# A change to a kernel

A Trainium2 kernel in raw Bass. Each change is traced through the code before it is run; then its result is given, and at the end why.

## The inputs

From the reference program:

~~~python
kernel_name = 'mk_audio_tower_d1_tok_audfeat2048_r4_b63ad5'
~~~

The reference program's inputs, by name, type and shape:

~~~text
x: float32 [128, 375, 64]
L0_tok_W: float32 [1024, 512]
L0_tok_b: float32 [512]
L0_tok_g1: float32 [1024]
L0_tok_b1: float32 [1024]
L0_tok_g2: float32 [512]
L0_tok_b2: float32 [512]
L0_attn_Wq: float32 [512, 16, 128]
L0_attn_Wk: float32 [512, 4, 128]
L0_attn_Wv: float32 [512, 4, 128]
L0_attn_Wo: float32 [2048, 512]
L0_ffn_gate_w: float32 [512, 8]
L0_ffn_w1: float32 [8, 512, 448]
L0_ffn_w2: float32 [8, 448, 512]
L0_ffn_w3: float32 [8, 512, 448]
L0_ffn_sw1: float32 [512, 448]
L0_ffn_sw2: float32 [448, 512]
L0_ffn_sw3: float32 [512, 448]
L0_ffn_expert_bias: float32 [8]
~~~

## The kernel

This version passes the check below. Parts that the changes do not touch are left out, as marked.

~~~python
from contextlib import ExitStack
import numpy as np
import concourse.bass as bass
from concourse import mybir
ALU = mybir.AluOpType
ACT = mybir.ActivationFunctionType
AX = mybir.AxisListType
F32 = mybir.dt.float32
F32R = mybir.dt.float32r
U32 = mybir.dt.uint32
P = 128
BATCH, FRAMES, FEAT, TIN = 128, 375, 64, 16
NPATCH = FRAMES // TIN
IN_DIM = TIN * FEAT
DIM = 512
TOK = BATCH * NPATCH
WSEQ = 16
WT = WSEQ * NPATCH
WIN = TOK // WT
ROWS = [128, 128, WT - 256]
TPW = len(ROWS)
KC = DIM // P
XC = IN_DIM // P
EPS_TOK = 1e-6
EPS_LN = 1e-5
def pieces(j):
    out, n, end = [], 128 * j, 128 * j + ROWS[j]
# ... lines 28 to 36 left out
def rows_of(i):
    return ROWS[i % TPW]
# ... lines 39 to 59 left out
def tokenise(nc, x, W, b, g1, b1, g2, b2, ident, h_sb, normed_t):
    with ExitStack() as ctx:
        def sb(name, shape, dt=F32):
            return ctx.enter_context(nc.sbuf_tensor(name, shape, dt))
        def sem(name):
            return ctx.enter_context(nc.semaphore(name))
# ... lines 66 to 90 left out
        xt_ps = ctx.enter_context(nc.psum_tensor("xt_ps", [P, 4, KC, P], F32))
        acc = ctx.enter_context(nc.psum_tensor("acc", [P, 2, DIM], F32))
        ht_ps = ctx.enter_context(nc.psum_tensor("ht_ps", [P, 2, KC, P], F32))
# ... lines 94 to 104 left out
        var_ready = [sem(f"var_ready{i}") for i in range(3)]
# ... lines 106 to 151 left out
        def _(pool):
# ... lines 153 to 159 left out
            for c in range(XC):
                pool.tensor_scalar(b1_wide[:, c, :], zeros[:], b1_col[:, c:c + 1], None, ALU.add)\
                    .then_inc(b1_spread, 1)
            def power(n, at):
                i, R, N = at[1] % 3, rows_of(at[1]), number(at)
                col = slice(i, i + 1)
                pool.wait_ge(mv_done[n], N + 1)
                pool.tensor_tensor(ve[n][0:R, col], mv[n][0:R, i, 1:2], eps[0:R, n:n + 1], ALU.add)\
                    .then_inc(var_ready[n], 1)
# ... lines 169 to 171 left out
                pool.wait_ge(var_ready[n], N + 1)
# ... lines 173 to 180 left out
            def store(at):
                (u, i), j = at, at[1] % TPW
                pool.wait_ge(ht_lo_done, number(at) + 1)
                pool.dma_start(normed_t[u * 2 + i // TPW, :, :, :, 128 * j:128 * j + ROWS[j]],
                             ht[:, i % 3, :, :, 0:ROWS[j]].bitcast(F32)).then_inc(ht_stored[i % 3], 16)
# ... lines 186 to 193 left out
        def _(act):
# ... lines 195 to 205 left out
            def patches_high(at):
# ... lines 207 to 209 left out
                for half in range(2):
                    act.wait_ge(xt_done, 2 * number(at) + half + 1)
                    act.copy(xt_hi[:, i % 2, half * KC:half * KC + KC, 0:R],
                             xt_ps[:, 2 * (i % 2) + half, :, 0:R]).then_inc(xt_hi_done, 1)
            def h_high(at):
# ... lines 215 to 218 left out
                act.copy(ht[:, i % 3, 0, :, 0:R], ht_ps[:, i % 2, :, 0:R]).then_inc(ht_hi_done, 1)
# ... lines 220 to 236 left out
        def _(pe):
            pe.wait_ge(b1_spread, XC)
            for c in range(XC):
                pe.wait_ge(w_in[c], 16)
                mm = pe.matmul(acc[:, 0, :], b1_wide[:, c, :], w_raw[:, c, :], start=c == 0, stop=c == XC - 1)
            mm.then_inc(bias_mm, 1)
            def patches_t(at):
                i, R = at[1], rows_of(at[1])
                pe.wait_ge(xhat_ready, number(at) + 1)
                for half in range(2):
                    if not first(at, 2):
                        pe.wait_ge(xt_lo_done, 2 * (number(at) - 2) + half + 1)
                    for c in range(KC):
                        k = half * KC + c
                        mm = pe.transpose(xt_ps[:, 2 * (i % 2) + half, c, 0:R],
                                          xin[0:R, i % 3, k * P:k * P + P], ident[0:R, 0:R])
                    mm.then_inc(xt_done, 1)
            def project(at):
# ... lines 255 to 260 left out
                for c in range(XC):
                    if first(at, 1):
                        pe.wait_ge(w_ready, c + 1)
                    for lhs, rhs in ((xt_hi, w_hi), (xt_lo, w_hi), (xt_hi, w_lo)):
                        mm = pe.matmul(acc[0:R, i % 2, :], lhs[:, i % 2, c, 0:R], rhs[:, c, :],
                                       start=c == 0 and lhs is xt_hi and rhs is w_hi,
                                       stop=c == XC - 1 and rhs is w_lo)
                mm.then_inc(acc_done, 1)
            def h_t(at):
# ... lines 270 to 273 left out
                for c in range(KC):
                    mm = pe.transpose(ht_ps[:, i % 2, c, 0:R], norm3[0:R, i % 2, c * P:c * P + P],
                                      ident[0:R, 0:R])
                mm.then_inc(ht_done, 1)
# ... lines 278 to 286 left out
        def _(dve):
            def weights_low():
# ... lines 289 to 293 left out
                dve.tensor_tensor(bias_row[:], acc[:, 0, :], bias_row[:], ALU.add).then_inc(bias_ready, 1)
# ... lines 295 to 306 left out
            def step(u, i):
# ... lines 308 to 311 left out
                if at := back(u, i, XHAT + 1):
                    k, R = at[1] % 2, rows_of(at[1])
                    for half in range(2):
                        dve.wait_ge(xt_hi_done, 2 * number(at) + half + 1)
                        chunks = slice(half * KC, half * KC + KC)
# ... lines 317 to 320 left out
                if at := projected:
                    k, R = at[1] % 2, rows_of(at[1])
                    dve.wait_ge(acc_done, number(at) + 1)
                    dve.tensor_tensor(proj[0:R, k, :], acc[0:R, k, :], bias_row[0:R, :], ALU.add)\
# ... lines 325 to 340 left out
                if at := to_h:
                    k, s, R = at[1] % 2, at[1] % 3, rows_of(at[1])
                    dve.wait_ge(centred, number(at) + 1)
                    dve.scalar_tensor_tensor(h_sb[0:R, number(at), :], proj[0:R, k, :], rstd[1][0:R, s:s + 1],
                                             b2_row[0:R, :], ALU.mult, ALU.add).then_inc(h_ready, 1)
# ... lines 346 to 355 left out
HEADS, KV_HEADS, HD = 16, 4, 128
REP = HEADS // KV_HEADS
GSEQ = 4
GT = GSEQ * NPATCH
GPW = WSEQ // GSEQ
QW = REP * HD
WCOLS = QW + 2 * HD + DIM
WPART = WCOLS // 2
EPS_QK = 1e-6
MASKED = -16384.0
BF16 = mybir.dt.bfloat16
TURNS = KV_HEADS * WIN // 2
TURNS_HEAD = WIN // 2
def attend(nc, Wq, Wk, Wv, Wo, ident, h_sb, normed_t):
    with ExitStack() as ctx:
        def sb(name, shape, dt=F32):
            return ctx.enter_context(nc.sbuf_tensor(name, shape, dt))
        def sem(name):
            return ctx.enter_context(nc.semaphore(name))
        w_raw = sb("aw_raw", [P, WPART])
        w_hi = sb("aw_hi", [P, 2, KC, WCOLS], F32R)
        w_lo = sb("aw_lo", [P, 2, KC, WCOLS], F32R)
        hn = sb("hn", [P, 2, 2, KC, WT], F32R)
        scratch = sb("scratch", [P, 2 * WPART])
        squares = scratch[:, 0:QW]
        rden = scratch[:, QW:QW + REP * GT]
        o_norm = scratch[:, QW + REP * GT:QW + 2 * REP * GT]
        normed = sb("normed", [P, 2, QW])
        ssq = sb("ssq", [P, 4, REP])
        var = sb("var", [P, 4, REP])
        rs = sb("rs", [P, 4, REP])
        minus_half = sb("aminus_half", [P, REP])
        q_t = sb("q_t", [P, 2, REP, WT], F32R)
        k_t = sb("k_t", [P, 2, WT], F32R)
        v = sb("v", [GT, 2, GPW, HD], F32R)
        e = sb("e", [GT, 2, REP * GT])
        p_hi = sb("p_hi", [GT, 2, REP * GT], F32R)
        p_lo = sb("p_lo", [GT, 2, REP * GT], F32R)
# ... lines 394 to 401 stand in the diff
        o_ps = ctx.enter_context(nc.psum_tensor("o_ps", [P, DIM], F32))
        den_ps = ctx.enter_context(nc.psum_tensor("den_ps", [P, DIM], F32))
        consts = sem("aconsts")
        mask_steps = sem("mask_steps")
        first_in = [sem(f"afirst_in{c}") for c in range(4)]
        w_in = sem("aw_in")
        w_hi_done = sem("aw_hi_done")
        w_lo_done = sem("aw_lo_done")
# ... lines 410 to 416 stand in the diff
        turned = sem("turned")
        turned_hi = sem("turned_hi")
        turned_lo = sem("turned_lo")
        v_hi_done = sem("v_hi_done")
        v_lo_done = sem("v_lo_done")
        scores_done = sem("scores_done")
        exp_done = sem("exp_done")
        p_hi_done = sem("p_hi_done")
        p_lo_done = sem("p_lo_done")
# ... lines 426 to 433 stand in the diff
        out_done = sem("out_done")
        h_added = sem("h_added")
        first_raw = [w_raw[:], normed[:].rearrange("p a n -> p (a n)")[:, 0:WPART], scratch[:, 0:WPART],
                     scratch[:, WPART:2 * WPART]]
        RAWS = len(first_raw)
        FIRST_PARTS = [(c, half) for half in range(2) for c in range(KC)]
        K = 1
        TILE_AT = [0, None, 1, 2]
        def count(at):
            return at[0] * 2 + at[1]
        def first_step(at, n=1):
            return isinstance(at[0], int) and count(at) < n
        def steps(eng, step):
            def both(u, i):
                step(earlier(u, i, 0, TURNS, 2), earlier(u, i, 1, TURNS, 2))
            run_steps(eng, TURNS, 2, 1, both)
        def slot(at):
            return at[0] // TURNS_HEAD % 2
        def part_source(head, c, half):
            rows = bass.ds(c * P, P)
            if half == 0:
                return [(0, Wq[rows, bass.ds(head * REP, REP), :].rearrange("p h d -> p (h d)"), QW),
                        (QW, Wk[rows, bass.ds(head, 1), :].rearrange("p h d -> p (h d)"), HD)]
            return [(0, Wv[rows, bass.ds(head, 1), :].rearrange("p h d -> p (h d)"), HD),
                    (HD, Wo[bass.ds((head * REP + c) * P, P), :], DIM)]
        def next_part(at):
            u, i = at
            return (u // TURNS_HEAD + 1) % 2, u % TURNS_HEAD, slice(i * WPART, i * WPART + WPART)
        block = ctx.enter_context(nc.Block())
        @block.sync
        def _(sp):
            def load_hn(at):
                u, i = at
                if not first_step(at, 2):
# ... lines 468 to 476 left out
            def load_part(head, c, half):
                for col, src, n in part_source(head, c, half):
                    sp.dma_start(w_raw[:, col:col + n], src).then_inc(w_in, 16)
            def step(front, rear):
                if front:
                    if not first_step(front):
# ... lines 483 to 488 left out
        def _(pool):
            pool.memset(minus_half[:], -0.5).then_inc(consts, 1)
            pool.memset(ones[:].bitcast(F32), 1.0).then_inc(consts, 1)
            pool.tensor_copy(ident_b[:], ident[0:GT, 0:GT]).then_inc(consts, 1)
            pool.memset(mask[:], 0.0).then_inc(mask_steps, 1)
            for j in range(GSEQ):
                part = mask[:, :, j * NPATCH:j * NPATCH + NPATCH]
                for side, (base, sign) in enumerate(((-j * NPATCH, 1), (j * NPATCH + NPATCH - 1, -1))):
                    pool.wait_ge(mask_steps, 1 + 2 * j + side)
                    pool.affine_select(out=part, in_=part, compare_op=ALU.is_ge, fill=MASKED, base=base,
                                       pattern=[[0, REP], [0, NPATCH]], channel_multiplier=sign)\
                        .then_inc(mask_steps, 1)
            pool.wait_ge(consts, 3)
            def step(front, rear):
                if front:
                    for s in range(4):
                        R = GT if s == K else ROWS[TILE_AT[s]]
                        pool.wait_ge(var_ready, 4 * count(front) + s + 1)
                        pool.tensor_tensor(rs[0:R, s, :], var[0:R, s, :], minus_half[0:R, :], ALU.pow)\
                            .then_inc(rs_ready, 1)
            steps(pool, step)
        @block.scalar
        def _(act):
            for n, (c, half) in enumerate(FIRST_PARTS):
                cols = slice(half * WPART, half * WPART + WPART)
                act.wait_ge(first_in[n % RAWS], 32 * (n // RAWS + 1))
                act.copy(w_hi[:, 0, c, cols], first_raw[n % RAWS]).then_inc(w_hi_done, 1)
            def step(front, rear):
                f, r = front and count(front), rear and count(rear)
                def exponent(g):
                    act.wait_ge(scores_done, 4 * r + g + 1)
                    if g >= 2 or not first_step(rear):
                        act.wait_ge(p_lo_done, 4 * r + g - 1)
                    act.activation(e[:, g % 2, :], turn_ps[0:GT, g % 2, 0:REP * GT], ACT.Exp,
                                   scale=float(HD) ** -0.5).then_inc(exp_done, 1)
                    if g >= 2 or not first_step(rear):
                        act.wait_ge(pv_done, 4 * r + g - 1)
                    act.wait_ge(exp_done, 4 * r + g + 1)
# ... lines 527 to 553 stand in the diff
                        act.wait_ge(out_done, TPW * r)
                    act.copy(o_t[:, 0, :, g * GT:g * GT + GT], o_norm[:].rearrange("p (h t) -> p h t", h=REP))\
                        .then_inc(o_hi_done, 1)
                def turned_high(s):
                    act.wait_ge(turned, 4 * f + s + 1)
                    if rear:
                        act.wait_ge(scores_done, 4 * r + 4)
                    if s == K:
                        act.copy(k_t[:, 0, :], turn_ps[:, s % 2, 0:WT]).then_inc(turned_hi, 1)
                    else:
                        j, R = TILE_AT[s], ROWS[TILE_AT[s]]
                        act.copy(q_t[:, 0, :, j * P:j * P + R],
                                 turn_ps[:, s % 2, 0:REP * R].rearrange("p (h t) -> p h t", h=REP))\
                            .then_inc(turned_hi, 1)
                if rear:
                    exponent(0)
                    exponent(1)
                if front:
# ... lines 572 to 592 stand in the diff
                    values_high()
                    for s in range(1, 4):
                        turned_high(s)
                    into, c, cols = next_part(front)
                    act.wait_ge(w_in, 32 * (f + 1))
                    if rear:
                        act.wait_ge(out_done, TPW * (r + 1))
                    act.copy(w_hi[:, bass.ds(into, 1), bass.ds(c, 1), cols].rearrange("p a b n -> p (a b n)"), w_raw[:])\
                        .then_inc(w_hi_done, 1)
            steps(act, step)
        @block.tensor
        def _(pe):
            pe.wait_ge(mask_steps, 1 + 2 * GSEQ)
            pe.wait_ge(consts, 3)
            def products(out, pairs, start, stop):
                for n, (lhs, rhs) in enumerate(pairs):
                    mm = pe.matmul(out, lhs, rhs, start=start and n == 0, stop=stop and n == len(pairs) - 1)
                return mm
            def weights(at, c, cols):
                return [w[:, bass.ds(slot(at), 1), c, cols].rearrange("p a n -> p (a n)") for w in (w_hi, w_lo)]
            def step(front, rear):
                f, r = front and count(front), rear and count(rear)
                def query(j, chunks=range(KC)):
                    i, R = front[1], ROWS[j]
                    if j == 0:
                        pe.wait_ge(hn_in[i], 16 * (front[0] + 1))
                        if not first_step(front):
                            pe.wait_ge(w_lo_done, 2 * KC + (front[0] // TURNS_HEAD) * WIN)
                    if j < 2 and rear and not first_step(rear):
                        pe.wait_ge(h_added, TPW * (r - 1) + 2 + j)
                    if j == 2:
                        pe.wait_ge(normalised, 4 * f + 1)
                    for c in chunks:
                        if j == 0 and first_step(front):
                            pe.wait_ge(w_lo_done, c + 1)
                        hi, lo = (hn[:, i, k, c, j * P:j * P + R] for k in range(2))
                        w, wl = weights(front, c, slice(0, QW))
                        mm = products(proj_ps[0:R, j % 2, :], ((hi, w), (lo, w), (hi, wl)), c == 0, c == KC - 1)
                    if KC - 1 in chunks:
                        mm.then_inc(raw_done, 1)
                def keys_values(g, chunks=range(KC)):
                    i = front[1]
                    if g == 0 and 0 in chunks and rear:
                        pe.wait_ge(v_lo_done, f)
                        pe.wait_ge(normalised, 4 * (f - 1) + K + 1)
                    if g == 0 and first_step(front):
                        pe.wait_ge(w_lo_done, 2 * KC)
                    for c in chunks:
                        hi, lo = (hn[:, i, k, c, g * GT:g * GT + GT] for k in range(2))
                        w, wl = weights(front, c, slice(QW, QW + 2 * HD))
                        mm = products(kv_ps[0:GT, g, :], ((hi, w), (lo, w), (hi, wl)), c == 0, c == KC - 1)
                    if g == GPW - 1:
                        mm.then_inc(raw_done, 1)
                def turn(s):
                    R = GT if s == K else ROWS[TILE_AT[s]]
                    pe.wait_ge(normalised, 4 * f + s + 1)
                    if s < 2 and rear:
                        pe.wait_ge(exp_done, 4 * r + 3 + s)
                    if s >= 2:
                        pe.wait_ge(turned_lo, 4 * f + s - 1)
                    for n in range(REP):
                        mm = pe.transpose(turn_ps[:, s % 2, n * R:n * R + R], normed[0:R, s % 2, n * HD:n * HD + HD],
                                          ident[0:R, 0:R])
                    mm.then_inc(turned, 1)
                def scores(g):
                    if g == 0:
                        pe.wait_ge(turned_lo, 4 * r + 4)
                    if g >= 2:
                        pe.wait_ge(exp_done, 4 * r + g - 1)
                    out = turn_ps[0:GT, g % 2, 0:REP * GT]
                    pe.matmul(out, ident_b[:], mask[:].rearrange("p h t -> p (h t)"), start=True, stop=False)
                    k_hi, k_lo = (k_t[:, k, g * GT:g * GT + GT] for k in range(2))
                    q_hi, q_lo = (q_t[:, k, :, g * GT:g * GT + GT] for k in range(2))
                    products(out, ((k_hi, q_hi), (k_lo, q_hi), (k_hi, q_lo)), False, True).then_inc(scores_done, 1)
                def attended(g):
                    pe.wait_ge(p_lo_done, 4 * r + g + 1)
                    if g == 0:
                        pe.wait_ge(v_lo_done, r + 1)
# ... lines 671 to 689 stand in the diff
                        pe.wait_ge(o_lo_done, 4 * r + 4)
                    if j < 2 and front:
                        pe.wait_ge(normalised, 4 * f + 3 + j)
                    elif j < 2:
                        pe.wait_ge(h_added, TPW * r)
                    else:
                        pe.wait_ge(h_added, TPW * r + 1)
                    for c in range(REP):
                        hi, lo = (o_t[:, k, c, j * P:j * P + R] for k in range(2))
                        w, wl = weights(rear, c, slice(QW + 2 * HD, WCOLS))
                        mm = products(proj_ps[0:R, (j + 1) % 2, :], ((hi, w), (lo, w), (hi, wl)), c == 0, c == REP - 1)
                    mm.then_inc(out_done, 1)
                if rear:
                    scores(0)
                    scores(1)
                if front:
                    query(0)
                if rear:
                    attended(0)
# ... lines 709 to 716 stand in the diff
                if rear:
                    attended(1)
# ... lines 719 to 726 stand in the diff
                if rear:
# ... lines 728 to 743 stand in the diff
                if rear:
                    output(0)
                if front:
                    turn(2)
                if rear:
                    output(1)
                if front:
                    turn(3)
                if rear:
                    output(2)
            steps(pe, step)
        @block.vector
        def _(dve):
            for n, (c, half) in enumerate(FIRST_PARTS):
                cols = slice(half * WPART, half * WPART + WPART)
                dve.wait_ge(w_hi_done, n + 1)
                dve.tensor_tensor(w_lo[:, 0, c, cols], first_raw[n % RAWS],
                                  w_hi[:, 0, c, cols].bitcast(F32), ALU.subtract).then_inc(w_lo_done, 1)
            def step(front, rear):
                f, r = front and count(front), rear and count(rear)
                def probs_low(g):
                    dve.wait_ge(p_hi_done, 4 * r + g + 1)
                    dve.tensor_tensor(p_lo[:, g % 2, :], e[:, g % 2, :], p_hi[:, g % 2, :].bitcast(F32), ALU.subtract)\
                        .then_inc(p_lo_done, 1)
# ... lines 768 to 776 stand in the diff
                    R = GT if s == K else ROWS[TILE_AT[s]]
                    dve.wait_ge(rs_ready, 4 * f + s + 1)
                    if s >= 2 or not first_step(front):
                        dve.wait_ge(turned, 4 * f + s - 1)
                    raw = kv_ps[0:GT, :, 0:HD] if s == K else \
                        proj_ps[0:R, TILE_AT[s] % 2, :].rearrange("p (h d) -> p h d", h=REP)
                    dve.tensor_tensor(normed[0:R, s % 2, :].rearrange("p (h d) -> p h d", h=REP), raw,
                                      rs[0:R, s, :].unsqueeze(2).broadcast_to([R, REP, HD]), ALU.mult)\
                        .then_inc(normalised, 1)
                def values_low():
                    dve.wait_ge(v_hi_done, f + 1)
                    dve.tensor_tensor(v[:, 1], kv_ps[0:GT, :, HD:2 * HD], v[:, 0].bitcast(F32), ALU.subtract)\
                        .then_inc(v_lo_done, 1)
# ... lines 790 to 800 stand in the diff
                def out_low(g):
                    dve.wait_ge(o_hi_done, 4 * r + g + 1)
                    cols = slice(g * GT, g * GT + GT)
                    dve.tensor_tensor(o_t[:, 1, :, cols], o_norm[:].rearrange("p (h t) -> p h t", h=REP),
                                      o_t[:, 0, :, cols].bitcast(F32), ALU.subtract).then_inc(o_lo_done, 1)
                def turned_low(s):
                    dve.wait_ge(turned_hi, 4 * f + s + 1)
                    if s == K:
                        dve.tensor_tensor(k_t[:, 1, :], turn_ps[:, s % 2, 0:WT], k_t[:, 0, :].bitcast(F32),
                                          ALU.subtract).then_inc(turned_lo, 1)
                    else:
                        j, R = TILE_AT[s], ROWS[TILE_AT[s]]
                        cols = slice(j * P, j * P + R)
                        dve.tensor_tensor(q_t[:, 1, :, cols],
                                          turn_ps[:, s % 2, 0:REP * R].rearrange("p (h t) -> p h t", h=REP),
                                          q_t[:, 0, :, cols].bitcast(F32), ALU.subtract).then_inc(turned_lo, 1)
                def add(j):
                    R = ROWS[j]
                    tile = h_sb[0:R, bass.ds((rear[0] % TURNS_HEAD) * TPU + rear[1] * TPW + j, 1), :]\
                        .rearrange("p a n -> p (a n)")
                    dve.wait_ge(out_done, TPW * r + j + 1)
                    dve.tensor_tensor(tile, proj_ps[0:R, (j + 1) % 2, :], tile, ALU.add).then_inc(h_added, 1)
                if rear:
                    probs_low(0)
                    probs_low(1)
                if front:
                    sums(0)
                if rear:
                    reciprocals(0)
                if front:
                    normalise(0)
                if rear:
# ... lines 833 to 839 left out
                if front:
                    sums(K)
                if rear:
                    reciprocals(2)
                if front:
                    normalise(K)
# ... lines 846 to 857 left out
                if front:
# ... lines 859 to 862 left out
                    turned_low(K)
                if rear:
                    add(0)
                if front:
                    turned_low(2)
                if rear:
                    add(1)
                if front:
                    turned_low(3)
                if rear:
                    add(2)
                if front:
                    into, c, cols = next_part(front)
                    dve.wait_ge(w_hi_done, 2 * KC + f + 1)
                    hi, lo = (w[:, bass.ds(into, 1), bass.ds(c, 1), cols].rearrange("p a b n -> p (a b n)")
                              for w in (w_hi, w_lo))
                    dve.tensor_tensor(lo, w_raw[:], hi.bitcast(F32), ALU.subtract).then_inc(w_lo_done, 1)
            steps(dve, step)
EXPERTS, HID = 8, 448
MC = -(-HID // P)
HCS = [min(P, HID - m * P) for m in range(MC)]
# ... lines 884 to 887 left out
PARTS = [(0, "up", slice(0, HID)), (HID, "gate", slice(MAIN, HID)), (GATE_AT, "gate", slice(0, MAIN))]
def products_of(m):
    if m == MC - 1:
        return [slice(MAIN, MAIN + P)]
    return [slice(at + m * P, at + m * P + P) for at in (0, GATE_AT)]
# ... lines 893 to 896 left out
TILES = WIN * TPW
# ... lines 898 to 900 left out
def route_and_share(nc, gate_w, bias, sw1, sw2, sw3, ident, h_sb, normed_t, rows, table, slots, expert_of):
    with ExitStack() as ctx:
        def sb(name, shape, dt=F32):
            return ctx.enter_context(nc.sbuf_tensor(name, shape, dt))
        def sem(name):
            return ctx.enter_context(nc.semaphore(name))
# ... lines 907 to 946 left out
        raw = sb("sraw", [P, KC, 2 * HID])
# ... lines 948 to 957 left out
        ht_ps = ctx.enter_context(nc.psum_tensor("fht_ps", [P, KC, P], F32))
        gate_ps = ctx.enter_context(nc.psum_tensor("gate_ps", [P, DIM], F32))
        gu_ps = ctx.enter_context(nc.psum_tensor("gu_ps", [P, 2, 2, DIM], F32))
        y_ps = ctx.enter_context(nc.psum_tensor("y_ps", [P, 2, DIM], F32))
# ... lines 962 to 970 left out
        var_ready = sem("fvar_ready")
# ... lines 972 to 1014 left out
        def _(sp):
            sp.dma_start(gate[:], gate_w.rearrange("(c p) e -> p c e", p=P)).then_inc(consts_in, 16)
            sp.dma_start(bias_row[:], bias.partition_broadcast(P)).then_inc(consts_in, 16)
            for at, w, cols in PARTS:
                sp.dma_start(raw[:, :, at:at + cols.stop - cols.start],
# ... lines 1020 to 1037 left out
            def step(u, i, v):
# ... lines 1039 to 1047 left out
                elif not (known(u) and u == SHARED) and i == MC:
# ... lines 1049 to 1059 left out
        def _(pool):
# ... lines 1061 to 1080 left out
            pool.affine_select(out=last, in_=last, compare_op=ALU.is_gt, fill=0.0, base=ROWS[-1], pattern=[[0, WIN]],
# ... lines 1082 to 1086 left out
            def step(u, i, v):
                if at := back(u, i, 0):
                    k, R, N = at[1] % 3, rows_of(at[1]), number(at)
                    col = slice(k, k + 1)
                    pool.wait_ge(mv_done, N + 1)
                    pool.tensor_tensor(ve[0:R, col], mv[0:R, k, 1:2], eps[0:R, :], ALU.add).then_inc(var_ready, 1)
                    pool.tensor_tensor(shift[0:R, col], mv[0:R, k, 0:1], minus_one[0:R, :], ALU.mult)\
                        .then_inc(shift_steps, 1)
                    pool.wait_ge(var_ready, N + 1)
# ... lines 1096 to 1103 left out
            for n in range(TILES):
                R = ROWS[n % TPW]
# ... lines 1106 to 1111 left out
        def _(act):
            act.wait_ge(consts_in, 32)
            act.copy(gate_parts[:, :, 0, :], gate[:]).then_inc(gate_hi_done, 1)
# ... lines 1115 to 1122 left out
            def high(at):
# ... lines 1124 to 1128 left out
                act.copy(ht[:, i % 3, 0, :, 0:R], ht_ps[:, :, 0:R]).then_inc(ht_hi_done, 1)
# ... lines 1130 to 1135 left out
            def hidden_high(v, m):
# ... lines 1137 to 1139 left out
                act.copy(hid_hi[0:HCS[m], m, :], hidden[0:HCS[m], m % 2, :]).then_inc(hid_hi_done, 1)
            def step(u, i, v):
# ... lines 1142 to 1151 left out
                if known(u) and u == 0 and i >= TPU - 2:
                    if i == TPU - 2:
                        act.wait_ge(w_in, 16 * 5)
                    for c in ((0, 1), (2, 3))[i - (TPU - 2)]:
                        act.copy(w13_hi[:, c, :], raw[:, c, :]).then_inc(w_hi_done, 1)
                if known(u) and u == 1 and i < MC:
                    act.copy(w2_hi[0:HCS[i], i, :], raw2[0:HCS[i], i, :]).then_inc(w_hi_done, 1)
# ... lines 1159 to 1166 left out
        def _(pe):
            pe.wait_ge(gate_ready, 1)
            def turn(at):
# ... lines 1170 to 1173 left out
                for c in range(KC):
                    mm = pe.transpose(ht_ps[:, c, 0:R], norm[0:R, i % 3, c * P:c * P + P], ident[0:R, 0:R])
                mm.then_inc(ht_done, 1)
            def gates(at):
# ... lines 1178 to 1181 left out
                for c in range(KC):
                    for k in range(2):
                        mm = pe.matmul(gate_ps[0:R, 0:2 * EXPERTS], ht[:, i % 3, k, c, 0:R],
                                       gate_parts[:, c].rearrange("p k e -> p (k e)"), start=c == 0 and k == 0,
                                       stop=c == KC - 1 and k == 1)
                mm.then_inc(gate_done, 1)
            def gate_and_up(v, m):
# ... lines 1189 to 1194 left out
                for k, cols in enumerate(products_of(m)):
                    for c in range(KC):
                        x_hi, x_lo = (xt[:, slot_of(v), s, c, :] for s in range(2))
                        w, wl = w13_hi[:, c, cols], w13_lo[:, c, cols]
                        for q, (lhs, rhs) in enumerate(((w, x_hi), (wl, x_hi), (w, x_lo))):
                            mm = pe.matmul(gu_ps[:, m % 2, k, 0:WT], lhs, rhs, start=c == 0 and q == 0,
                                           stop=c == KC - 1 and q == 2)
                mm.then_inc(gu_done, 1)
            def down(v, j):
                R, tok = ROWS[j], slice(j * P, j * P + ROWS[j])
# ... lines 1205 to 1208 left out
                for c in range(MC):
# ... lines 1210 to 1212 left out
                    for q, (lhs, rhs) in enumerate(((h, w2_hi), (hl, w2_hi), (h, w2_lo))):
                        mm = pe.matmul(y_ps[0:R, j % 2, :], lhs, rhs[0:HCS[c], c, :], start=c == 0 and q == 0,
                                       stop=c == MC - 1 and q == 2)
                mm.then_inc(y_done, 1)
            def step(u, i, v):
# ... lines 1218 to 1221 left out
                if v is not None:
                    if i < MC:
                        gate_and_up(v, i)
                    elif i == MC:
# ... lines 1226 to 1230 left out
            def count_ranks():
# ... lines 1232 to 1234 left out
                for t in range(TILES - 1):
                    after = TILES - 1 - t
                    mm = pe.matmul(ranks_ps[:, t + 1:TILES, :], ones_b[:],
                                   both[:, t, :].unsqueeze(1).broadcast_to([P, after, EXPERTS]), start=False,
                                   stop=t == TILES - 2)
                mm.then_inc(ranks_done, 1)
# ... lines 1241 to 1249 left out
        def _(dve):
# ... lines 1251 to 1262 left out
            def add(v, j):
                R = ROWS[j]
                tile = h_sb[0:R, bass.ds(v * TPW + j, 1), :].rearrange("p a n -> p (a n)")
                dve.wait_ge(y_done, TPW * v + j + 1)
                dve.tensor_tensor(tile, y_ps[0:R, j % 2, :], tile, ALU.add).then_inc(h_added, 1)
            def step(u, i, v):
                m = i - 1
                piece = v is not None and 0 <= m < MC
                if at := back(u, i, LOGITS):
                    dve.wait_ge(gate_done, number(at) + 1)
                    R = rows_of(at[1])
                    dve.tensor_reduce(logits[0:R, bass.ds(number(at), 1), :].rearrange("p a e -> p (a e)"),
                                      gate_ps[0:R, 0:2 * EXPERTS].rearrange("p (k e) -> p e k", k=2), AX.X, ALU.add)\
                        .then_inc(logits_ready, 1)
                if v is not None and i == 0 and not (known(v) and v == 0):
                    add(v - 1, 1)
                    add(v - 1, 2)
                if v is not None and i == TPU - 1:
                    add(v, 0)
# ... lines 1282 to 1298 left out
                if known(u) and u == 0 and i >= TPU - 2:
                    for c in ((0, 1), (2, 3))[i - (TPU - 2)]:
                        dve.wait_ge(w_hi_done, c + 1)
                        dve.tensor_tensor(w13_lo[:, c, :], raw[:, c, :], w13_hi[:, c, :].bitcast(F32), ALU.subtract)\
# ... lines 1303 to 1312 left out
            def over_experts(a):
                return a.unsqueeze(2).broadcast_to(grid)
            def over_tiles(a):
                return a.unsqueeze(1).broadcast_to(grid)
# ... lines 1317 to 1321 left out
            then(dve.tensor_reduce(best[:], logits[:], AX.X, ALU.max))
            dve.tensor_tensor(work[:], logits[:], over_experts(best[:]), ALU.subtract).then_inc(centred, 1)
            dve.wait_ge(exp_done, 1)
            then(dve.tensor_reduce(best[:], scores[:], AX.X, ALU.add))
            then(dve.reciprocal(slot_f[:], best[:]))
            then(dve.tensor_tensor(scores[:], scores[:], over_experts(slot_f[:]), ALU.mult))
            then(dve.tensor_tensor(work[:], scores[:], over_tiles(bias_row[:]), ALU.add))
            add(SHARED - 1, 1)
            add(SHARED - 1, 2)
# ... lines 1331 to 1333 left out
            for k in range(2):
                hidden_parts(SHARED, k)
                then(dve.tensor_reduce(best[:], work[:], AX.X, ALU.max))
                then(dve.tensor_tensor(key[:], work[:], over_experts(best[:]), ALU.is_equal))
                then(dve.tensor_tensor(key[:], key[:], over_tiles(falling[:]), ALU.mult))
                then(dve.tensor_reduce(best[:], key[:], AX.X, ALU.max))
                then(dve.tensor_tensor(chosen[k][:], key[:], over_experts(best[:]), ALU.is_equal))
                if k == 0:
                    then(dve.scalar_tensor_tensor(work[:], chosen[0][:], -3e38, work[:], ALU.mult, ALU.add))
                then(dve.tensor_tensor(chosen[k][:], chosen[k][:], over_experts(valid[:]), ALU.mult))
            hidden_parts(SHARED, 2)
            then(dve.tensor_tensor(key[:], chosen[0][:], chosen[1][:], ALU.add))
            dve.tensor_copy(both[:], key[:]).then_inc(counts_ready, 1)
            then(dve.tensor_reduce(counts[:], key[:].rearrange("p t e -> p e t"), AX.X, ALU.add))
            dve.tensor_copy(per_row[:], counts[:]).then_inc(counts_ready, 1)
            hidden_parts(SHARED, 3)
            for k in range(2):
                then(dve.tensor_tensor(work[:], chosen[k][:], scores[:], ALU.mult))
                then(dve.tensor_reduce(payload[:, :, k, 1].bitcast(F32), work[:], AX.X, ALU.add))
            add(SHARED, 0)
# ... lines 1354 to 1357 left out
            then(dve.tensor_tensor(over[:], counts[:].unsqueeze(2).broadcast_to(wide),
                                   limits[:].unsqueeze(1).broadcast_to(wide), ALU.is_gt))
            then(dve.tensor_reduce(blocks[:], over[:], AX.X, ALU.add))
            then(dve.tensor_copy(upto[:], blocks[:]))
            for n in range(1, EXPERTS):
                then(dve.tensor_tensor(upto[:, n:n + 1], upto[:, n - 1:n], blocks[:, n:n + 1], ALU.add))
            then(dve.tensor_tensor(start[:], upto[:], blocks[:], ALU.subtract))
            then(dve.tensor_scalar(start[:], start[:], float(SLOTS), None, ALU.mult))
            then(dve.tensor_tensor(rank[:], ranks_ps,
                                   over_tiles(start[:]), ALU.add))
            for k in range(2):
                then(dve.tensor_tensor(work[:], chosen[k][:], rank[:], ALU.mult))
                then(dve.tensor_reduce(slot_f[:], work[:], AX.X, ALU.add))
# ... lines 1371 to 1373 left out
            then(dve.tensor_tensor(passed[:], block_no[:].unsqueeze(2).broadcast_to(wide),
                                   upto[:].unsqueeze(1).broadcast_to(wide), ALU.is_ge))
            then(dve.tensor_reduce(expert_f[:], passed[:], AX.X, ALU.add))
            dve.tensor_scalar(expert_of[:], expert_f[0:1, :], float(EXPERTS - 1), None, ALU.min).then_inc(slots_ready, 1)
            dve.tensor_scalar(turnstile[:, 0:1], turnstile[:, 0:1], 1.0, None, ALU.mult).then_inc(slots_ready, 1)
            add(SHARED, 1)
            add(SHARED, 2)
            for v in range(SHARED + 1, WIN):
                for m in range(MC):
                    hidden_parts(v, m)
                for j in range(TPW):
                    add(v, j)
def run_experts(nc, w1, w2, w3, ident, rows, table, expert_of, routed_out):
    with ExitStack() as ctx:
        def sb(name, shape, dt=F32):
            return ctx.enter_context(nc.sbuf_tensor(name, shape, dt))
        def sem(name):
            return ctx.enter_context(nc.semaphore(name))
        HALVES = SLOTS // P
        w13 = {"up": w3, "gate": w1}
        raw = sb("eraw", [P, KC, 2 * HID])
# ... lines 1395 to 1409 left out
        xt_ps = ctx.enter_context(nc.psum_tensor("ext_ps", [P, HALVES, KC, P], F32))
        gu_ps = ctx.enter_context(nc.psum_tensor("egu_ps", [P, MC, 2, SLOTS], F32))
        y_ps = ctx.enter_context(nc.psum_tensor("ey_ps", [P, HALVES, DIM], F32))
# ... lines 1413 to 1443 left out
        def _(sp):
            def step(after, front, rear):
                if after:
                    f = count(after)
                    e = sp.value_load(expert_of[0:1, bass.ds(f, 1)], min_val=0, max_val=EXPERTS - 1)
                    for c in range(KC):
                        if not is_first(after):
                            sp.wait_ge(w_lo_done, KC * (f - 1) + c + 1)
                        for at, w, cols in PARTS:
                            sp.dma_start(raw[:, c, at:at + cols.stop - cols.start],
# ... lines 1454 to 1480 left out
        def _(act):
            def step(after, front, rear):
                f, r = front and count(front), rear and count(rear)
                def weights(at, c):
# ... lines 1485 to 1488 left out
                    act.copy(w13_hi[:, i, c], raw[:, c]).then_inc(w_hi_done, 1)
# ... lines 1490 to 1493 left out
                    act.copy(w2_hi[0:HCS[c], i, c, :], raw2[0:HCS[c], c, :]).then_inc(w_hi_done, 1)
                def rows_high(half):
                    act.wait_ge(turned, HALVES * f + half + 1)
                    act.copy(xt_hi[:, front[1], :, half * P:half * P + P], xt_ps[:, half]).then_inc(turned_hi, 1)
# ... lines 1498 to 1502 left out
                def hidden_high(m):
# ... lines 1504 to 1506 left out
                    act.copy(hid_hi[0:HCS[m], m, :], hidden[0:HCS[m], m % 2, :]).then_inc(hid_hi_done, 1)
                def take(half):
# ... lines 1509 to 1511 left out
                    act.copy(y[:, half, :], y_ps[:, half, :]).then_inc(y_taken, 1)
# ... lines 1513 to 1536 left out
        def _(pe):
            def step(after, front, rear):
                f, r = front and count(front), rear and count(rear)
                def gate_and_up(m):
# ... lines 1541 to 1545 left out
                    for k, cols in enumerate(products_of(m)):
                        for c in range(KC):
# ... lines 1548 to 1550 left out
                            for q, (lhs, rhs) in enumerate(((w, xt_hi), (wl, xt_hi), (w, xt_lo))):
                                mm = pe.matmul(gu_ps[:, m, k, :], lhs, rhs[:, i, c, :], start=c == 0 and q == 0,
                                               stop=c == KC - 1 and q == 2)
                    mm.then_inc(gu_done, 1)
                def turn(half):
# ... lines 1556 to 1559 left out
                    for c in range(KC):
                        mm = pe.transpose(xt_ps[:, half, c, :], gathered[:, i, half, c * P:c * P + P], ident[:])
                    mm.then_inc(turned, 1)
                def down(c):
# ... lines 1564 to 1567 left out
                    for half in range(HALVES):
                        tok = slice(half * P, half * P + P)
                        h, hl = hid_hi[0:HCS[c], c, tok], hid_lo[0:HCS[c], c, tok]
                        for q, (lhs, rhs) in enumerate(((h, w2_hi), (hl, w2_hi), (h, w2_lo))):
                            mm = pe.matmul(y_ps[:, half, :], lhs, rhs[0:HCS[c], i, c, :], start=c == 0 and q == 0,
                                           stop=c == MC - 1 and q == 2)
                        if c == MC - 1:
                            mm.then_inc(y_done, 1)
                    if c < MC - 1:
                        mm.then_inc(down_done, 1)
# ... lines 1578 to 1588 left out
        def _(dve):
            def step(after, front, rear):
                f, r = front and count(front), rear and count(rear)
                def weights(at, c):
                    i = at[1]
                    dve.wait_ge(w_hi_done, 2 * (KC * count(at) + c + 1))
                    dve.tensor_tensor(w13_lo[:, i, c], raw[:, c], w13_hi[:, i, c].bitcast(F32), ALU.subtract)
# ... lines 1596 to 1604 left out
                def rows_low(half):
                    dve.wait_ge(turned_hi, HALVES * f + half + 1)
                    i, cols = front[1], slice(half * P, half * P + P)
# ... lines 1608 to 1633 left out
def combine(nc, h_sb, slots, routed_out, out):
    RING = 4
    flat = out.rearrange("b p d -> (b p) d")
    with ExitStack() as ctx:
# ... lines 1638 to 1643 left out
        def _(pool):
            for n in range(TILES):
                R = ROWS[n % TPW]
# ... lines 1647 to 1653 left out
        def _(dve):
            for n in range(TILES):
                R = ROWS[n % TPW]
                dve.wait_ge(picked_in[n % RING], 32 * (n // RING + 1))
                for k in range(2):
                    if k:
                        dve.wait_ge(added, 2 * n + 1)
                    dve.tensor_tensor(h_sb[0:R, n, :], h_sb[0:R, n, :], picked[0:R, n % RING, k, :], ALU.add)\
                        .then_inc(added, 1)
        @block.sync
        def _(sp):
            for n in range(TILES):
                w, j = divmod(n, TPW)
                sp.wait_ge(added, 2 * n + 2)
                sp.dma_start(flat[w * WT + P * j:w * WT + P * j + ROWS[j], :], h_sb[0:ROWS[j], n, :])\
                    .then_inc(stored, 16)
            sp.wait_ge(stored, 16 * TILES)
def build(nc, x, W, b, g1, b1, g2, b2, Wq, Wk, Wv, Wo, gate_w, w1, w2, w3, sw1, sw2, sw3, bias, out):
# ... lines 1672 to 1675 left out
    with ExitStack() as ctx:
        ident = ctx.enter_context(nc.sbuf_tensor("ident", [P, P], F32))
        h_sb = ctx.enter_context(nc.sbuf_tensor("h_sb", [P, WIN * TPW, DIM], F32))
        constants(nc, ident)
        tokenise(nc, x, W, b, g1, b1, g2, b2, ident, h_sb, normed_t)
        attend(nc, Wq, Wk, Wv, Wo, ident, h_sb, normed_t)
        slots = ctx.enter_context(nc.sbuf_tensor("slots", [P, 2, TILES], U32))
        expert_of = ctx.enter_context(nc.sbuf_tensor("expert_of", [1, BLOCKS], U32))
        route_and_share(nc, gate_w, bias, sw1, sw2, sw3, ident, h_sb, normed_t, rows, table, slots, expert_of)
        run_experts(nc, w1, w2, w3, ident, rows, table, expert_of, routed_out)
        combine(nc, h_sb, slots, routed_out, out)
def constants(nc, ident):
    with nc.semaphore("cleared") as cleared, nc.Block() as block:
        @block.gpsimd
        def _(pool):
            pool.memset(ident[:], 0.0).then_inc(cleared, 1)
            pool.wait_ge(cleared, 1)
            pool.affine_select(out=ident[:], in_=ident[:], compare_op=ALU.not_equal, fill=1.0, base=0,
# ... lines 1694 to 1710 left out
~~~

## The check

Each version is built for the chip and then run in the instruction-level simulator with its race detector on. The run must end, and the outputs must be finite and agree with the reference within bounds. A version can fail by a data race, a semaphore race, a deadlock, NaN or inf, wrong values, a read of memory that it has not written, or a refusal by the build. The simulator fills memory that was never written with NaN and refuses most reads of bytes that still belong to an earlier tile.

## Change 1, to the kernel above

~~~diff
--- before.py
+++ after.py
@@ -394,8 +394,7 @@
         o_t = sb("o_t", [P, 2, REP, WT], F32R)
         ident_b = sb("ident_b", [GT, GT], BF16)
         mask = sb("mask", [GT, REP, GT], BF16)
-        ones = sb("ones", [GT, 2], F32R)
-        rden_col = sb("rden_col", [GT, REP])
+        ones = sb("ones", [GT, P], F32R)
         kv_ps = ctx.enter_context(nc.psum_tensor("kv_ps", [P, GPW, 2 * HD], F32))
         proj_ps = ctx.enter_context(nc.psum_tensor("proj_ps", [P, 2, DIM], F32))
         turn_ps = ctx.enter_context(nc.psum_tensor("turn_ps", [P, 2, DIM], F32))
@@ -410,7 +409,6 @@
         hn_in = [sem(f"hn_in{i}") for i in range(2)]
         raw_done = sem("raw_done")
         squared = sem("squared")
-        summed = sem("summed")
         var_ready = sem("avar_ready")
         rs_ready = sem("rs_ready")
         normalised = sem("normalised")
@@ -426,8 +424,6 @@
         pv_done = sem("pv_done")
         den_done = sem("den_done")
         rden_ready = sem("rden_ready")
-        rden_spread = sem("rden_spread")
-        rden_taken = sem("rden_taken")
         o_norm_ready = sem("o_norm_ready")
         o_hi_done = sem("o_hi_done")
         o_lo_done = sem("o_lo_done")
@@ -527,27 +523,22 @@
                     act.copy(p_hi[:, g % 2, :], e[:, g % 2, :]).then_inc(p_hi_done, 1)
                 def square(s):
                     act.wait_ge(raw_done, 4 * f + s + 1)
-                    if s or not first_step(front):
-                        act.wait_ge(summed, 4 * f + s)
-                    else:
+                    if not first_step(front):
+                        act.wait_ge(var_ready, 4 * (f - 1) + s + 1)
+                    elif s == 0:
                         act.wait_ge(w_lo_done, 2 * KC)
-                    if s == K:
-                        act.activation(squares[0:GT, :].rearrange("p (g d) -> p g d", g=GPW), kv_ps[0:GT, :, 0:HD],
-                                       ACT.Square).then_inc(squared, 1)
-                    else:
-                        j = TILE_AT[s]
-                        act.activation(squares[0:ROWS[j], :], proj_ps[0:ROWS[j], j % 2, :], ACT.Square)\
-                            .then_inc(squared, 1)
+                    R = GT if s == K else ROWS[TILE_AT[s]]
+                    for n in range(REP):
+                        raw = kv_ps[0:GT, n, 0:HD] if s == K else \
+                            proj_ps[0:R, TILE_AT[s] % 2, n * HD:n * HD + HD]
+                        taken = act.activation(squares[0:R, n * HD:n * HD + HD], raw, ACT.Square,
+                                               accum_out=ssq[0:R, s, n:n + 1])
+                    taken.then_inc(squared, 1)
                 def values_high():
                     if rear:
                         act.wait_ge(pv_done, 4 * r + 4)
                     act.wait_ge(normalised, 4 * f + K + 1)
                     act.copy(v[:, 0], kv_ps[0:GT, :, HD:2 * HD]).then_inc(v_hi_done, 1)
-                def take_reciprocals(g):
-                    act.wait_ge(rden_spread, 4 * r + g + 1)
-                    if g or not first_step(rear):
-                        act.wait_ge(o_norm_ready, 4 * r + g)
-                    act.copy(rden[:], den_ps[:, 0:REP * GT]).then_inc(rden_taken, 1)
                 def out_high(g):
                     act.wait_ge(o_norm_ready, 4 * r + g + 1)
                     if g == 0 and not first_step(rear):
@@ -572,21 +563,17 @@
                     square(0)
                 if rear:
                     exponent(2)
-                    take_reciprocals(0)
                     out_high(0)
                     exponent(3)
-                    take_reciprocals(1)
                     out_high(1)
                 if front:
                     square(K)
                 if rear:
-                    take_reciprocals(2)
                     out_high(2)
                 if front:
                     square(2)
                     turned_high(0)
                 if rear:
-                    take_reciprocals(3)
                     out_high(3)
                 if front:
                     square(3)
@@ -671,19 +658,9 @@
                     if g or not first_step(rear):
                         pe.wait_ge(o_norm_ready, 4 * r + g)
                     hi, lo = p_hi[:, g % 2, :], p_lo[:, g % 2, :]
-                    for n in range(REP):
-                        head = slice(n * GT, n * GT + GT)
-                        mm = products(den_ps[0:GT, REP * GT + 2 * n:REP * GT + 2 * n + 2],
-                                      ((hi[:, head], ones[:]), (lo[:, head], ones[:])), True, True)
-                    mm.then_inc(den_done, 1)
+                    products(den_ps[:, 0:REP * GT], ((ones[:], hi), (ones[:], lo)), True, True).then_inc(den_done, 1)
                     products(o_ps[:, 0:REP * GT], ((v[:, 0, g, :], hi), (v[:, 0, g, :], lo), (v[:, 1, g, :], hi)),
                              True, True).then_inc(pv_done, 1)
-                def spread(g):
-                    pe.wait_ge(rden_ready, 4 * r + g + 1)
-                    for n in range(REP):
-                        mm = pe.transpose(den_ps[:, n * GT:n * GT + GT],
-                                          rden_col[:, n:n + 1].broadcast_to([GT, P]), ident[0:GT, 0:GT])
-                    mm.then_inc(rden_spread, 1)
                 def output(j):
                     R = ROWS[j]
                     if j == 0:
@@ -709,8 +686,6 @@
                     scores(2)
                 if front:
                     keys_values(0, range(0, 1))
-                if rear:
-                    spread(0)
                 if front:
                     keys_values(0, range(1, KC))
                     keys_values(1)
@@ -719,8 +694,6 @@
                     scores(3)
                 if front:
                     keys_values(2, range(0, 1))
-                if rear:
-                    spread(1)
                 if front:
                     keys_values(2, range(1, KC))
                     keys_values(3)
@@ -728,16 +701,12 @@
                     attended(2)
                 if front:
                     query(1, range(0, 2))
-                if rear:
-                    spread(2)
                 if front:
                     query(1, range(2, KC))
                 if rear:
                     attended(3)
                 if front:
                     turn(0)
-                if rear:
-                    spread(3)
                 if front:
                     query(2)
                     turn(K)
@@ -768,9 +737,6 @@
                 def sums(s):
                     R = GT if s == K else ROWS[TILE_AT[s]]
                     dve.wait_ge(squared, 4 * f + s + 1)
-                    dve.tensor_reduce(ssq[0:R, s, :], squares[0:R, :].rearrange("p (h d) -> p h d", h=REP), AX.X,
-                                      ALU.add).then_inc(summed, 1)
-                    dve.wait_ge(summed, 4 * f + s + 1)
                     dve.tensor_scalar(var[0:R, s, :], ssq[0:R, s, :], 1.0 / HD, EPS_QK, ALU.mult, ALU.add)\
                         .then_inc(var_ready, 1)
                 def normalise(s):
@@ -790,11 +756,11 @@
                 def reciprocals(g):
                     dve.wait_ge(den_done, 4 * r + g + 1)
                     if g or not first_step(rear):
-                        dve.wait_ge(rden_spread, 4 * r + g)
-                    dve.reciprocal(rden_col[:], den_ps[0:GT, REP * GT:REP * GT + 2 * REP:2]).then_inc(rden_ready, 1)
+                        dve.wait_ge(o_norm_ready, 4 * r + g)
+                    dve.reciprocal(rden[:], den_ps[:, 0:REP * GT]).then_inc(rden_ready, 1)
                 def divide(g):
                     dve.wait_ge(pv_done, 4 * r + g + 1)
-                    dve.wait_ge(rden_taken, 4 * r + g + 1)
+                    dve.wait_ge(rden_ready, 4 * r + g + 1)
                     if g or not first_step(rear):
                         dve.wait_ge(o_lo_done, 4 * r + g)
                     dve.tensor_tensor(o_norm[:], o_ps[:, 0:REP * GT], rden[:], ALU.mult).then_inc(o_norm_ready, 1)
~~~

### Trace

1. Hunks in order.
- Allocations: `ones` becomes [92, 128] F32R; `rden_col` goes.
- Semaphores `summed`, `rden_spread`, `rden_taken` go.
- `square(s)`: four ACT activations with `accum_out` into `ssq[0:R, s, n]`; new waits on `var_ready`. `take_reciprocals` goes, along with its four calls.
- PE `attended`: one denominator product into `den_ps[:, 0:368]`; `spread` and its four calls go.
- DVE `sums`: the reduce goes. `reciprocals` writes `rden`; `divide` waits on `rden_ready`.

2. Sizes. NPATCH = 23, GT = 92, WT = 368, ROWS = 128, 128, 112, REP = GPW = 4. `REP * GT` is 368. Scratch is 1280 columns: `squares` 0:512, `rden` 512:880, `o_norm` 880:1248. The three views do not overlap. `ones` grows by 504 bytes per partition and `rden_col` frees 16, so the space sum is skipped.

3. Denominator product. The stationary operand `ones[:]` is [92, 128], the moving one `hi` is [92, 368], both F32R. The output is 128 x 368 fp32, 1472 bytes, within one 2 KiB bank; the Trainium skill caps a matmul at 512 fp32 columns. Each output row holds sum over the 92 keys of p_hi + p_lo, the same on all 128 partitions. `rden` therefore holds on each partition what the spread used to replicate. `pool.memset(ones[:].bitcast(F32), 1.0)` covers the whole wider tile, and PE passes `pe.wait_ge(consts, 3)` first. No unwritten byte is read.

4. May PE overwrite `den_ps` while DVE reads it? `attended(g)` waits `o_norm_ready, 4 * r + g`. That count comes from `divide(g - 1)`, which waits `rden_ready, 4 * r + g`, completed by `reciprocals(g - 1)`. Trip r = 0, g = 1: `o_norm_ready` 1 implies `rden_ready` 1. Trip r = 1, g = 0: `o_norm_ready` 4 implies `rden_ready` 4. The write follows the read, and ACT no longer touches this bank.

5. May `reciprocals(g)` overwrite `rden` before it is used, or block for ever? It waits `o_norm_ready, 4 * r + g`, an increment from its own engine, so `divide(g - 1)` must be earlier in the DVE queue. Some calls are left out (lines 833-839 and 846-857). However, `reciprocals(g)` already waits `den_done, 4 * r + g + 1`, and `attended(g)` needs `o_norm_ready, 4 * r + g`, both before and after the change. In the passing code the same queue order was therefore already compulsory: a `divide(g - 1)` placed later would have hung it. The new wait adds no cycle.

6. First write of `rden`. Columns 512:880 are also parts of `first_raw[2]` and `first_raw[3]`. DVE reads those itself in the prologue; ACT reads them before its `w_hi_done`. The first rear step follows front step 0, where DVE waited `squared` 1, which followed ACT's `act.wait_ge(w_lo_done, 2 * KC)` = 8. All prologue readers are done.

7. `square(s)` values. For s = 0, 2, 3 the source is `proj_ps[0:R, TILE_AT[s] % 2, n * HD:n * HD + HD]`, [R, 128]. For K it is `kv_ps[0:92, n, 0:128]`, n = 0..3, one per group of GSEQ = 4 sequences. `ssq[0:R, s, n:n + 1]` gets the sum over 128 columns, as the deleted reduce gave per head or per group. `var` then scales by 1 / HD and adds EPS_QK. The Trainium skill describes ScalarE's accumulator output as adding results along the free dimension, with PSUM inputs allowed. All dtypes here are fp32.

8. Does one increment cover four activations? Only the last has `taken.then_inc(squared, 1)`. The Trainium skill says ScalarE's queue is strict FIFO; it does not separately spell out that an ACT completion covers earlier ones. The four write disjoint `ssq` columns, and the last instruction's completion carries `squared`. DVE's `dve.wait_ge(squared, 4 * f + s + 1)` then precedes its read. With in-order execution on one datapath the read is ordered; a little doubt stays about the accumulator write.

9. Reuse of `ssq` slot s. At f = 1, s = 0 ACT waits `var_ready` 1; s = 3 waits 4. At f = 2, s = 1 it waits 4 + 2 = 6. At the last f = 31, s = 3 it waits 4 * 30 + 4 = 124. Each is exactly the count after `sums(s)` of the step before has read that slot. At f = 0 no reader exists. `var_ready` has one incrementing engine, so the count has one meaning.

10. Reuse of `squares`. With `summed` gone, `square(0)` at f = 0 and `square(K)` both write columns 0:512, and no wait on the completion of the first stands between them. Is this a race? Nobody reads `squares` any more, since the DVE reduce was the sole reader. The remaining overlap is write after write by one engine with a strict FIFO queue, with increasing element order on the same pipeline. Stale bytes cannot reach a consumer. A detector strict about same-engine writes is the only exposure; the Trainium skill reports same-engine read-after-write hazards, and no write-after-write one.

11. PSUM banks around `square`. DVE reads `proj_ps` in `normalise(s)` after `rs_ready`, which follows `var_ready`, which follows `squared`; hence ACT has finished with that bank. For PE, `query(2)` waits `normalised, 4 * f + 1`, so bank 0 is past the squares of s = 0. `output(0)` and `output(1)` wait `normalised` 4f + 3 and 4f + 4 before writing banks 1 and 0. For `kv_ps`, `values_high` waits `normalised, 4 * f + K + 1`, and the next `keys_values(0)` waits `v_lo_done, f`. The chain the reduce used to carry is preserved by `squared`.

12. Cycle check with front and rear. PE: scores, `query(0)`, `attended(0)`, then `attended(1)` needing `divide(0)`. DVE before it needs `normalise(0)`, hence pool, `sums(0)`, `square(0)`, `raw_done` from `query(0)`, already earlier in PE's queue. ACT's `exponent(2)` needs `pv_done` 4r + 1 from `attended(0)` and scores already placed. `out_high(0)` needs `divide(0)` only. The new `var_ready` waits look back a whole step. Removing `spread` and `take_reciprocals` removes waits with their increments; no printed line still names them.

13. `rden` RAW: `divide` waits `rden_ready, 4 * r + g + 1` on its own engine, which covers the same-engine stale read that the Trainium skill warns of. The divisor is a sum of exponentials with unmasked keys, so it is positive.

14. Forecast. No certain fault was found. The riskiest new access is the repeated ACT write to `squares` and `ssq`: `squares` has no reader, and `act.wait_ge(var_ready, 4 * (f - 1) + s + 1)` closes `ssq`. The residual risk is a detector objection to the unordered-by-semaphore writes on ACT. A pass is expected.

Verdict before the run: it passes the check (chance of passing: 80 in 100).

### Result

The version failed with a data race.

~~~text
RaceCondition: Single-core race (core 0)
WRITE(scratch) without proper synchronization with prior op WRITE(scratch) which is Activation instruction #137, but this WRITE is only synchronized with Activation instructions through #136.
Prior Instruction I-2282 : ACT Activation wait:S[aw_lo_done]>=8 out=[dt.float32@scratch_set:[[1280, 128], [1, 128]], dt.float32@ssq_set:[[16, 128], [1, 1]]] in=[dt.float32@proj_ps_set:[[1024, 128], [1, 128]], 0, 1, 0] func=ActivationFunctionType.Square 
Current Instruction I-2287 : ACT Activation wait:S[raw_done]>=2 out=[dt.float32@scratch_set:[[1280, 92], [1, 128]], dt.float32@ssq_set+4:[[16, 92], [1, 1]]] in=[dt.float32@kv_ps_set:[[1024, 92], [1, 128]], 0, 1, 0] func=ActivationFunctionType.Square 
~~~

## Trying a fix

Step 10 names the overlap. I-2282 (#137) is `square(0)` with `n` = 0; I-2287 is `square(K)` with `n` = 0, covered only through #136. Deleting the `summed` wait removed the ordering. `square` needs its predecessor's completion, `squared` at `4 * f + s`.

~~~diff
--- before.py
+++ after.py
@@ -528,4 +528,6 @@
                     elif s == 0:
                         act.wait_ge(w_lo_done, 2 * KC)
+                    if s or not first_step(front):
+                        act.wait_ge(squared, 4 * f + s)
                     R = GT if s == K else ROWS[TILE_AT[s]]
                     for n in range(REP):
~~~

The wait at `square(K)` needs `squared` 1, raised by the fourth activation, so coverage reaches past #137. At f = 1, s = 0 it needs 4, already issued by the same queue, hence no cycle. The four writes inside one square are disjoint. The `var_ready` waits still protect `ssq`. The remaining risk is a second fault in the new denominator path that the early stop hid, or in a left-out line; a pass is likely. Chance of passing: 88 in 100.

The patched version passed the check.

The run confirms that the `squared` wait closes the reported pair and that no second fault lay behind it; the patched version was not run on a chip. The patch cures the fault and keeps the whole change. At f = 0 it gives up letting one `square` start before the previous one completes. At s = 0 from f = 1 on it repeats order: ACT's `exponent(0)` already waits for scores that follow `turned_lo`, `normalised` and `squared` 4f.

## Why change 1 failed

The message states the deciding rule: a write needs synchronization with an earlier overlapping write, here even on the same engine. Before the change, `act.wait_ge(summed, 4 * f + s)` supplied it through DVE, whose reduce had itself waited on `squared`. `raw_done` cannot replace it, since at f = 0 PE's `keys_values` does not depend on `square(0)`.

On a chip the collision is likely harmless (not run): after the reduce is removed, no printed line reads `squares`; `ssq` uses separate columns. The Trainium skill's PSUM page also calls ScalarE's queue strict FIFO. The wait supplies a real completion order, but protects dead data.

The trace in hindsight. Step 10 failed. It asked the right question about columns 0:512, then closed it with "Nobody reads `squares` any more" and with the strict FIFO queue. It did name a strict detector as "the only exposure", but let these two arguments outweigh it, though the check counts unordered accesses whether or not the data are used.

The printed code held the clue. The replacement for the deleted wait leaves only `raw_done` at f = 0, s = 1, and elsewhere in `attend` ACT waits on its own `exp_done` before `p_hi`'s copy reads `e`. Asking which semaphore carries the completion of `square(0)` to `square(K)` gives none.

Step 14 named the very objection that came, but repeated the error by leaving it as residual risk and forecasting a pass. Step 9 is right about `ssq`, but its `var_ready` wait reaches only as far as `sums(s)` of the step before: it does not order `square(s)` after `square(s - 1)` of the same step, which the writes to `squares` need. The patched version adds that order. Step 12 is wrong in a detail that plays no part in the failure: after the first rear step `out_high(0)` also waits `out_done, TPW * r`, which looks back a step.

To carry over. When a change removes a buffer's only reader and the wait that came with it, check whether that wait also ordered successive writes to the buffer. In this check, overlapping ACT writes need a completion order carried by semaphores, directly or through another engine, or an explicit drain between them, even if nothing reads the result.
